# A change to a kernel

A Trainium2 kernel in raw Bass. Each change is traced through the code before it is run; then its result is given, and at the end why.

## The inputs

From the reference program:

~~~python
kernel_name = 'mk_vit_tower_cls_d1_tok_img256_r4_d1f86f'
~~~

The reference program's inputs, by name, type and shape:

~~~text
x: float32 [64, 64, 64, 1]
cls_tok: float32 [1, 1, 64]
L0_tok_p_w: float32 [3, 32]
L0_tok_p_b: float32 [32]
L0_tok_fw1: float32 [4, 32, 32, 12, 12, 2]
L0_tok_fw2: float32 [4, 32, 32, 12, 12, 2]
L0_tok_w_w: float32 [4, 32, 32]
L0_tok_w_b: float32 [4, 32]
L0_tok_bn_g: float32 [4, 32]
L0_tok_bn_b: float32 [4, 32]
L0_tok_q_w: float32 [32, 1]
L0_tok_q_b: float32 [1]
L0_attn_kln_weight: float32 [8, 1, 8]
L0_attn_kln_bias: float32 [8, 1, 8]
L0_attn_vln_weight: float32 [8, 1, 8]
L0_attn_vln_bias: float32 [8, 1, 8]
L0_ffn_router_w: float32 [8, 64]
L0_ffn_w1: float32 [8, 64, 64]
L0_ffn_b1: float32 [8, 64]
L0_ffn_w2: float32 [8, 64, 64]
L0_ffn_b2: float32 [8, 64]
~~~

## The kernel

This version passes the check below. Parts that the changes do not touch are left out, as marked.

~~~python
import numpy as np
import concourse.bass as bass
from concourse import mybir
from contextlib import ExitStack
BATCH, SIDE, CHANNELS, LAYERS = 64, 64, 32, 4
KX_HALF, KY = 12, 12
KX = 2 * KX_HALF
KYH = KY // 2
POSITIONS = SIDE * SIDE
SAMPLES = BATCH * POSITIONS
QUAD = 4
QUADS = BATCH // QUAD
FEATURE_ROWS = 3
PASSES = LAYERS - 1
# ... lines 15 to 19 left out
TOKENS = SIDE + 1
LN_EPS = 1e-5
SLOTS = BATCH // 2 + 1
GRID_LINE = np.linspace(0.0, 1.0, SIDE, dtype=np.float32)
GRID_SPREAD = float(np.mean((GRID_LINE.astype(np.float64) - 0.5) ** 2))
def transform_tables():
    kx = np.concatenate([np.arange(KX_HALF), [-KX_HALF], -np.arange(1, KX_HALF)]).astype(np.float64)
    ky = np.arange(KY, dtype=np.float64)
    pos = np.arange(SIDE, dtype=np.float64)
    ang = 2 * np.pi * np.outer(pos, ky) / SIDE
    fy = np.zeros((2, QUAD, 32, 2, KY, QUAD))
    for half in range(2):
        for j in range(QUAD):
            fy[half, j, :, 0, :, j] = np.cos(ang[half * 32:half * 32 + 32])
            fy[half, j, :, 1, :, j] = -np.sin(ang[half * 32:half * 32 + 32])
    fy = fy.reshape(2, 128, 96).transpose(1, 0, 2)
    fyt = np.zeros((QUAD, 32, 2, 32))
    for half in range(2):
        fyt[:, :, half, 0:KY] = np.cos(ang[half * 32:half * 32 + 32])
        fyt[:, :, half, KY:2 * KY] = -np.sin(ang[half * 32:half * 32 + 32])
    ang = 2 * np.pi * np.outer(pos, kx) / SIDE
    fx = np.zeros((2, SIDE, 2, KX))
    fx[0, :, 0], fx[1, :, 0] = np.cos(ang), np.sin(ang)
    fx[0, :, 1], fx[1, :, 1] = -np.sin(ang), np.cos(ang)
    fx2 = np.zeros((2, 4, 16, 2, 2, 2, 2, KX))
    for tile in range(4):
        for i in range(16):
            h, bb = tile // 2, tile % 2
            g, xx = i // 4, i % 4
            for layout, x in ((0, 16 * tile + i), (1, 16 * g + 8 * h + 4 * bb + xx)):
                for s in range(2):
                    fx2[layout, tile, i, s, :, s] = fx[:, x]
    fx2 = fx2.reshape(2, 128, 192).transpose(1, 0, 2)
    order = (np.arange(4)[:, None] + 4 * np.arange(16)[None, :]).reshape(-1)
    ang = 2 * np.pi * np.outer(kx, pos[order]) / SIDE
    ix = np.zeros((2, KX, 2, SIDE))
    ix[0, :, 0], ix[1, :, 0] = np.cos(ang), -np.sin(ang)
    ix[0, :, 1], ix[1, :, 1] = np.sin(ang), np.cos(ang)
    ix2 = np.zeros((128, 128))
# ... lines 59 to 69 stand in the diff
    grids[1] = GRID_LINE[None, :]
    p = np.arange(128)
    ident = np.eye(128, dtype=np.float32)
    average = (p[:, None] % 32 == p[None, :] % 32).astype(np.float32) / QUAD
    image_of = (p[:, None] // 32 == np.arange(32)[None, :]).astype(np.float32)
    split_rows = (p[:, None] % 64 == np.arange(32)[None, :]).astype(np.float32)
    head = np.arange(64) // HEAD_DIM
    heads = (head[:, None] == head[None, :]).astype(np.float32) / np.float32(TOKENS)
    heads = np.concatenate([heads, heads])
    sign = np.zeros((128, 1), np.float32)
    sign[0:32], sign[32:64] = 0.5, -0.5
    real = (p < 32).astype(np.float32)[:, None]
    ones = np.ones((128, 1), np.float32)
    line = np.tile(GRID_LINE - np.float32(0.5), (128, 1))
    picks = np.tile(np.repeat(np.eye(EXPERTS, dtype=np.float32), 64, axis=1), (3, 1))
    falling = np.tile(np.arange(EXPERTS, 0, -1, dtype=np.float32), (128, 1))
    return (grids.reshape(FEATURE_ROWS, POSITIONS),
            np.ascontiguousarray(np.concatenate([ident, average, image_of, heads, falling, split_rows, sign, real,
                                                 ones, line], axis=1)), picks)
def tower_kernel(nc, images, p_rows, p_cols, mode_w, conv_w, conv_t, layer_cols, q_cols, cls_tok, head_rows,
                 router_t, w1_t, b1_cols, w2_rows, b2_rows, fy_d, fx_d, fyt_d, fx2_d, ix_d, iy_d, grids_d, masks_d,
# ... lines 91 to 97 left out
    dram = lambda name, shape: nc.dram_tensor(name, shape, fp32, kind="Internal").ap()
    maps_d = dram("maps", [PASSES, QUADS, 128, POSITIONS])
    mixed_d = dram("mixed_modes", [2 * KX, KYH, CHANNELS, 2 * BATCH])
    half_d = dram("half_inverse", [KY * 2, 4, 16, BATCH * CHANNELS])
    proj_d = dram("projected_modes", [4, KY * KX_HALF * BATCH])
    line_d = dram("projected_half", [KY * 2, 4, 16, BATCH])
    tok_d = dram("token_maps", [BATCH, 8, 512])
    ctx = ExitStack()
    with ctx:
        def sem(name):
            return ctx.enter_context(nc.semaphore(name))
        def sems(name, n=2):
            return [sem(f"{name}{i}") for i in range(n)]
# ... lines 111 to 117 left out
        ps = ctx.enter_context(nc.psum_tensor("ps", [128, 8, 512], fp32))
        view = lambda at, n: arena[:, at:at + n]
        A_MODES = 0
        A_RING = A_MODES + BATCH * KY * KX_HALF
# ... lines 122 to 137 left out
        gtile = [t.rearrange("p (x n) -> p x n", x=16) for t in xhalf]
# ... lines 139 to 141 left out
        last_modes = view(A_G, KY * 768).rearrange("p (y n) -> p y n", y=KY)
# ... lines 143 to 145 left out
        spect = view(A_G, 576)
        expand = view(A_G + 576, BATCH * CHANNELS)
        expconv = view(A_G + 576 + BATCH * CHANNELS, BATCH // 2 * CHANNELS)
        first_stage = [view(at, 8 * 576).rearrange("p (q n) -> p q n", q=8) for at in (A_STAGE, A_OUT)]
        feats = [inputs_r[:, u * POSITIONS:(u + 1) * POSITIONS] for u in range(2)]
        exphigh, explow = small_r[:, 0:1024], small_r[:, 1024:2048]
        packed = view(A_RING, 2560)
        kx_last = view(A_RING + 2560, 768)
        x_last = view(A_RING, 768)
        g_last = view(A_RING + 3328, 1024).rearrange("p (x b) -> p x b", x=16)
        lines = view(A_RING, 2048)
        stream = [*h_out, *h_in, view(A_MODES, POSITIONS), view(A_MODES + POSITIONS, POSITIONS)]
        top = [A_SMALL]
        def take(n):
            top[0] += n
            return view(top[0] - n, n)
        fy = take(192).rearrange("p (h n) -> p h n", h=2)
        fx = take(48)
# ... lines 164 to 170 stand in the diff
        head_mask, falling, split_rows = masks[:, 288:352], masks[:, 352:360], masks[:, 360:392]
        sign, real, ones, line = masks[:, 392:393], masks[:, 393:394], masks[:, 394:395], masks[:, 395:459]
        conv_all = take(128 * (LAYERS + 1))
        wbd = [conv_all[:, 128 * l:128 * l + 128] for l in range(LAYERS)]
        wbd_t = conv_all[:, 128 * LAYERS:]
        lcols = [take(3) for _ in range(LAYERS)]
        qcols = take(2)
        p0, prow = take(32), take(32)
        pcol = take(4)
        prt = take(128)
        p0c, prc = take(32), take(32)
        sums_x2 = take(64)
        sums_oo, sums_ox = take(KY), take(KY)
        weighed = take(KY)
        gam = take(3)
        gam_all = take(6)
        by_x, by_y, junk_x, junk_y = (take(64) for _ in range(4))
        first_row, junk_row = take(64), take(64)
        cols2 = take(2)
        (x2_sum, m_sum, pair_sum, zero_sum, r1, r2, r3, mean, var, root, inv, t2, t4, qp, q4, qbias, eps_col,
         skip_sum, square_sum, unused, f1, f2, f3, f4) = (take(1) for _ in range(24))
        scale = [take(1) for _ in range(LAYERS)]
        shift = [take(1) for _ in range(LAYERS)]
        placed = take(124)
        mode_q = take(32)
        hrows = take(256)
# ... lines 197 to 199 left out
        layer_in = sem("layer_in")
        tables_in, late_in, zeroed, grids_in = sem("tables_in"), sem("late_in"), sem("zeroed"), sem("grids_in")
        img_turned, part_full, spect_full = sem("img_turned"), sem("part_full"), sem("spect_full")
        part_a, part_v, spect_a, spect_v = sem("part_a"), sem("part_v"), sem("spect_a"), sem("spect_v")
        exp_ready, prt_ready, prod_full, conv_exp = sem("exp_ready"), sem("prt_ready"), sem("prod_full"), sem("conv_exp")
        exp_high, exp_low = sem("exp_high"), sem("exp_low")
        squared, gam_ready, gam_full, gam_read = sem("squared"), sem("gam_ready"), sem("gam_full"), sem("gam_read")
        spread_full_0, spread_ev_0 = sem("first_full"), sems("first_ev")
        first_st = sem("first_st")
        f_in, f_high, f_low = sems("f_in"), sem("f_high"), sem("f_low")
        modes_st = sems("modes_st")
        w_in, signed = sems("w_in", RING), sem("signed")
        mix_full, mix_ev, mix_sq = sem("mix_full"), sem("mix_ev"), sem("mix_sq")
        x2_full, x2_ev = sem("x2_full"), sem("x2_ev")
        mix_st, kx_in = sems("mix_st"), sems("kx_in")
        ix_full, ix_ev, ix_st, ix_head = sem("ix_full"), sems("ix_ev"), sems("ix_st"), sem("ix_head")
        cols_ready, cols_full, var_ready, root_ready = (sem("cols_ready"), sem("cols_full"), sem("var_ready"),
                                                        sem("root_ready"))
        norm_ready = sem("norm_ready")
# ... lines 219 to 224 stand in the diff
        q_ready, q_full, q_read = sem("q_ready"), sem("q_full"), sem("q_read")
        z_ready = sem("z_ready")
        pm_full, pm_ev, pm_st = sem("pm_full"), sem("pm_ev"), sem("pm_st")
        kl_in, xl_full, xl_ev, xl_st, gl_in = sem("kl_in"), sem("xl_full"), sem("xl_ev"), sem("xl_st"), sem("gl_in")
        stream_in, fin_full = sems("stream_in", 6), sem("fin_full")
        bank_full, bank_ev, line_st = sem("bank_full"), sem("bank_ev"), sem("line_st")
        vchain = sem("vchain")
        COLS = SLOTS * DIM
        MAPS = (BATCH // 2) * DIM
        TCOLS = SLOTS * 128
        as_slots = lambda t: t.rearrange("p (s d) -> p s d", d=DIM)
        as_heads = lambda t: t.rearrange("p (g d) -> p g d", d=HEAD_DIM)
        top[0] = A_P
        h0, n1, dev, sq, kk, vk, hsum = (take(COLS) for _ in range(7))
        pick = take(256).bitcast(bf16)
        b2p = [take(DIM // 2).bitcast(bf16) for _ in range(3)]
        assert top[0] <= A_SMALL
        top[0] = 0
        n1t = take(TCOLS)
        hid = [n1t] + [take(TCOLS) for _ in range(EXPERTS // 2 - 1)]
        combt = take(TCOLS // 2).bitcast(bf16)
# ... lines 246 to 266 left out
        tok_in, cls_in = sem("tok_in"), sem("cls_in")
        ln_sum, ln_root = sem("ln_sum"), sem("ln_root")
        n1_ready, kv_ready = sem("n1_ready"), sem("kv_ready")
        n2_ready = sem("n2_ready")
        job_full = sems("job_full")
        job_ev = sems("job_ev")
        n2_high = sem("n2_high")
        parted = sem("parted")
        exp_out = sem("exp_out")
        spread_full, spread_ev = sem("spread_full"), sem("spread_ev")
        split_ready = sem("split_ready")
        out_ready = sem("out_ready")
        stored = sem("stored")
# ... lines 280 to 299 left out
        def sync_late_constants(sp):
            for i in range(2):
                rows = slice(64 * i, 64 * i + 64)
                sp.dma_start(router[rows], router_t).then_inc(tok_in, 16)
                sp.dma_start(w1[rows].rearrange("p (e f) -> p e f", e=EXPERTS), w1_t).then_inc(tok_in, 16)
# ... lines 305 to 324 left out
        def spans(a, n):
            return slice(a, a + n), slice(HEADS * a, HEADS * (a + n))
# ... lines 327 to 336 left out
        def scalar_tokens(act):
            def evac(k, dst, rows, width):
                wait_full(act, k)
                src = ps[0:rows, bank(k):bank(k) + 4, :].rearrange("p b n -> p (b n)")[:, 0:width]
# ... lines 341 to 355 left out
            def gelu(p):
                for i, (at, n) in enumerate(PARTS):
# ... lines 358 to 368 left out
        def tensor_tokens(pe):
            def begin(k):
                pe.wait_ge(job_ev[k % 2], k // 2)
            def cols(k, rows, width):
                return ps[rows, bank(k):bank(k) + 4, :].rearrange("p b n -> p (b n)")[:, 0:width]
            def turn(k, tiles, source, rows):
                begin(k)
                for i, t in enumerate(tiles):
                    last = nc.tensor.transpose(cols(k, rows, 2048)[:, 128 * i:128 * i + 128], source[:, t, :],
# ... lines 378 to 380 left out
            low, high = slice(0, 64), slice(64, 128)
# ... lines 382 to 384 left out
            for k, tiles in zip((J_N1T, J_N1T2, J_N1C), groups):
                turn(k, tiles, as_slots(n1), low)
# ... lines 387 to 391 left out
            for e, k in ((0, J_KV), (1, J_KV2)):
                begin(k)
                rows = slice(64 * e, 64 * e + 64)
                for t in range(BATCH // 2):
                    last = nc.tensor.matmul(cols(k, low, 2048)[:, 64 * t:64 * t + 64], k3[rows, t, :],
                                            v3[rows, t, :], start=True, stop=True)
                last.then_inc(job_full[k % 2], 1)
            for k, tiles in ((J_ATT, groups[0]), (J_ATT2, groups[1])):
                for e in range(2):
# ... lines 401 to 403 left out
                    for i, t in enumerate(tiles):
                        last = nc.tensor.matmul(cols(k, slice(64 * e, 64 * e + 64), 2048)[:, 64 * i:64 * i + 64],
# ... lines 406 to 419 left out
            for i, (k, tiles) in enumerate(zip((J_N2T, J_N2T2, J_N2C), groups)):
                pe.wait_ge(n2_ready, i + 1)
                begin(k)
                for j, t in enumerate(tiles):
                    for rows in (low, high):
                        last = nc.tensor.matmul(cols(k, rows, 2048)[:, 128 * j:128 * j + 128], as_slots(n2)[:, t, :],
# ... lines 426 to 431 left out
            for t in range(SLOTS):
                for i, part in enumerate((rth, rtl)):
                    last = nc.tensor.matmul(cols(J_LOG, slice(0, 128), 264)[:, 8 * t:8 * t + 8],
                                            n2r[:, 128 * t:128 * t + 128], part, start=(i == 0), stop=(i == 1))
            last.then_inc(job_full[J_LOG % 2], 1)
            def up(p):
                for i, (at, n) in enumerate(PARTS):
                    k = J_UP + 3 * p + i
                    begin(k)
                    for j, part in enumerate((w1h, w1l)):
# ... lines 442 to 449 left out
            for i, tiles in enumerate(groups):
                turn(J_CT + i, tiles, comb3, slice(0, 24))
            for i in range(3):
                wait_evacuated(pe, J_CT + i)
            def second_layer(k, step, c, width, parts, first, last_one):
                weights, tokens = step
                for i, (at, n) in enumerate(parts):
# ... lines 457 to 464 left out
            for p in range(EXPERTS // 2):
                for j, (at, n) in enumerate(SPREAD):
# ... lines 467 to 475 left out
                    if j < 4:
                        if p == 0:
                            for i, bias in enumerate(biases):
# ... lines 479 to 486 left out
            for i, step in enumerate(biases + experts):
# ... lines 488 to 490 left out
            for c in range(16):
                last = nc.tensor.transpose(cols(J_OUT + 2, slice(0, 128), 2048)[:, 128 * c:128 * c + 128],
# ... lines 493 to 495 left out
            nc.tensor.transpose(cols(J_OUT + 3, slice(0, 128), 64), outt[0:64, 2048:2176], ident[0:64, 0:64])\
                .then_inc(job_full[(J_OUT + 3) % 2], 1)
        def vector_first_norms(dve, link, a, n, k):
            sl, hd = spans(a, n)
            at = slice(DIM * a, DIM * (a + n))
# ... lines 501 to 532 left out
        def vector_chain(dve, links):
# ... lines 534 to 537 left out
            for i, (a, n) in enumerate(NORMED):
# ... lines 539 to 544 left out
            dve.wait_ge(fin_full, QUADS)
# ... lines 546 to 561 left out
            def last_norm(i, a, n):
                x3, d3, q3 = (as_slots(t)[:, a:a + n, :] for t in (h1, dev, sq))
                at = slice(DIM * a, DIM * (a + n))
# ... lines 565 to 589 left out
            for i, (k, (at, n)) in enumerate(zip((J_N2T, J_N2T2, J_N2C), PARTS)):
# ... lines 591 to 643 left out
            for p in range(EXPERTS // 2):
                for j, (at, n) in enumerate(SPREAD):
# ... lines 646 to 654 left out
            for i in range(2):
                here = slice(1024 * i, 1024 * i + 1024)
# ... lines 657 to 661 left out
        def layout(l):
            return l % 2
        SETS = {}
        order = []
        for q in range(QUADS + 1):
            for h in range(2):
                if q < QUADS:
# ... lines 669 to 671 left out
        for i, key in enumerate(order):
# ... lines 673 to 676 left out
        def quad_of(l, q):
            return QUADS * l + q
        def slot_use(l, q):
            return QUADS // 2 * l + q // 2
        def mode_of(l, ky):
            return KY * l + ky
        def stores_before(l):
            return 16 * QUADS * l
        def mix_order(l):
            steps = []
            for p in range(KYH):
                steps += [("mix", 2 * p), ("mix", 2 * p + 1)]
                if p and l < PASSES and p < KYH - 1:
                    steps.append(("inverse", p - 1))
            if l < PASSES:
                steps += [("sums", 0), ("inverse", KYH - 2), ("norm", 0), ("inverse", KYH - 1)]
            else:
                steps += [("sums", 0), ("norm", 0)]
# ... lines 695 to 700 stand in the diff
        block = ctx.enter_context(nc.Block())
        @block.sync
        def _(sp):
            for dst, src in ((img[0:BATCH, :], images), (fy.rearrange("p h n -> p (h n)"), fy_d), (fx, fx_d),
                             (masks, masks_d), (p0, p_rows[0:1, :].broadcast_to([128, 32]))):
                sp.dma_start(dst, src).then_inc(tables_in, 16)
            for j in range(QUAD):
                sp.dma_start(pcol[32 * j:32 * j + 32, :], p_cols).then_inc(tables_in, 16)
            sp.wait_ge(zeroed, 4)
            for row in (BATCH, 96):
                sp.dma_start(img[row:row + FEATURE_ROWS, :], grids_d).then_inc(grids_in, 16)
            sp.dma_start(prow[BATCH:BATCH + FEATURE_ROWS, :], p_rows[1:4, :]).then_inc(grids_in, 16)
            def features(u):
                for row in (0, 64):
                    sp.dma_start(img[row:row + 32, :], images[32 * u:32 * u + 32, :]).then_inc(f_in[u], 16)
            sp.wait_ge(img_turned, 1)
            sp.wait_ge(gam_ready, 1)
            sp.wait_ge(squared, 1)
# ... lines 719 to 732 left out
            def store_columns(ky, a, b, done):
                sp.dma_start(half_d[2 * ky:2 * ky + 2].rearrange("r x g n -> (r x g) n")[:, a:b],
# ... lines 735 to 742 left out
                                     .rearrange("o (k n) -> o k n", n=2 * BATCH)).then_inc(mix_st[p % 2], 16)
            def bring_back(l, p):
                sp.wait_ge(mix_st[p % 2], 64 * (KYH // 2 * l + p // 2 + 1))
                if p >= 2:
                    sp.wait_ge(ix_full, 2 * mode_of(l, 2 * (p - 2) + 1) + 2)
                for h in range(2):
                    sp.dma_start(kxin[p % 2][64 * h:64 * h + 48].rearrange("k (o n) -> k o n", o=16),
                                 mixed_d[:, p, 16 * h:16 * h + 16, :]).then_inc(kx_in[p % 2], 16)
            def store_inverse(l, ky):
                for g in range(2):
                    sp.wait_ge(ix_ev[g], mode_of(l, ky) + 1)
                if ky < KY - 1:
                    store_columns(ky, 0, 2048, ix_st[ky % 2])
                else:
                    store_columns(ky, 0, HEAD, ix_head)
            def input_load(l, q, h):
                sp.dma_start(half(h_in[q % 2], h), maps_d[l - 1, q, :, 2048 * h:2048 * h + 2048])\
# ... lines 760 to 766 stand in the diff
                    store_modes(l, p)
                    if p == 0 and l:
                        for q in range(2):
                            sp.wait_ge(map_st[q], stores_before(l))
                            for h in range(2):
                                input_load(l, q, h)
                    bring_back(l, p)
                    if p:
                        for ky in (2 * p - 2, 2 * p - 1):
                            store_inverse(l, ky)
                for ky in (KY - 2, KY - 1):
                    store_inverse(l, ky)
                sp.wait_ge(ix_st[0], 16 * KYH * (l + 1))
                sp.wait_ge(ix_st[1], 16 * (KYH * (l + 1) - 1))
                sp.wait_ge(ix_head, 16 * (l + 1))
                g_load(0)
                store_columns(KY - 1, HEAD, 2048, ix_st[1])
                sp.wait_ge(ix_st[1], 16 * KYH * (l + 1))
                g_load(1)
            def layer_pass(l):
                for q in range(QUADS):
                    for h in range(2):
                        for pair in range(2):
                            sp.wait_ge(a_free[pair], set_of(l, "out", q, h) + 1)
                        if l < PASSES - 1 or q < QUADS - 2:
                            sp.dma_start(maps_d[l, q, :, 2048 * h:2048 * h + 2048], half(h_out[q % 2], h))\
                              .then_inc(map_st[q % 2], 16)
                        if l and q + 2 < QUADS:
                            input_load(l, q + 2, h)
                    if q + 2 < QUADS:
                        g_load(q + 2)
            for l in range(PASSES):
                mix(l)
                layer_pass(l)
            FIRST = (QUADS - 2, QUADS - 1)
            CONSUMED = [*FIRST, *range(QUADS - 2)]
            def stream_load(k):
                sp.dma_start(stream[k % 6], maps_d[PASSES - 1, CONSUMED[k]]).then_inc(stream_in[k % 6], 16)
            for s in range(2):
                sp.wait_ge(map_st[s], stores_before(PASSES) - 32)
            for pair in range(2):
                sp.wait_ge(a_full[pair], PER_PASS * PASSES)
            stream_load(2)
            stream_load(3)
            sp.wait_ge(x2_full, mode_of(LAYERS - 1, KY - 1) + 1)
# ... lines 812 to 815 left out
            for k in range(6, QUADS):
                sp.wait_ge(fin_full, k - 5)
                stream_load(k)
            sp.wait_ge(fin_full, QUADS)
# ... lines 820 to 824 left out
                      .then_inc(line_st, 16)
            sp.wait_ge(line_st, 16 * 8)
            for c in range(len(GROUPS)):
                group_load(sp, c)
            sync_tokens(sp)
        @block.gpsimd
        def _(pool):
            def weights(l, ky):
                pool.dma_start(ring[ky % RING].rearrange("p k n -> p (k n)"), mode_w[l, ky])\
                    .then_inc(w_in[ky % RING], 16)
            def negate(l, ky):
                pool.wait_ge(w_in[ky % RING], 16 * (KY // RING * l + ky // RING + 1))
                for m in range(2):
                    w = ring[ky % RING][64 * m + 32:64 * m + 64, :, 0:32]
                    nc.gpsimd.tensor_scalar(w, w, -1.0, None, ALU.mult).then_inc(signed, 1)
            pool.wait_ge(zeroed, 3)
            for l in range(LAYERS):
                for j in range(QUAD):
# ... lines 843 to 849 stand in the diff
            for j in range(QUAD):
                pool.dma_start(wbd_t[32 * j:32 * j + 32, 32 * j:32 * j + 32], conv_t).then_inc(layer_in, 16)
            pool.dma_start(hrows.rearrange("p (a d) -> p a d", a=4),
                           head_rows.unsqueeze(0).broadcast_to([128, 4, DIM])).then_inc(late_in, 16)
            for ky in range(RING):
                weights(0, ky)
            for s in range(2):
                pool.wait_ge(spread_ev_0[s], 4)
            for j in range(QUAD):
                for r in range(2):
                    for m in range(2):
                        at = 144 * (2 * r + m)
                        dst = modes_run[64 * m + 32 * r:64 * m + 32 * r + 32, 0:32]\
                            .rearrange("p (q j) t n -> p j q (t n)", j=QUAD)[:, j]
                        pool.dma_start(dst, first_stage[0][32 * j:32 * j + 32, :, at:at + 144])\
                            .then_inc(modes_st[0], 16)
            for ky in range(RING):
                negate(0, ky)
            def place(l, batch):
                pool.wait_ge(xs_ev, 2 * quad_of(l, 4 * batch + 3) + 2)
                if batch == 0:
                    pool.wait_ge(x2_full, mode_of(l, KY - 1) + 1)
# ... lines 872 to 880 left out
            for l in range(LAYERS):
                for ky in range(KY):
                    pool.wait_ge(mix_full, mode_of(l, ky) + 1)
                    if ky + RING < KY:
# ... lines 885 to 887 left out
                    else:
                        if ky + RING == KY:
                            negate(l, KY - 1)
                        if l + 1 < LAYERS:
                            weights(l + 1, ky + RING - KY)
                if l + 1 < LAYERS:
                    for ky in range(RING):
                        negate(l + 1, ky)
                    for batch in range(QUADS // 4):
                        place(l, batch)
            pool.wait_ge(pm_ev, 1)
            for k in range(4):
                pool.dma_start(proj_d[:, 0:8192].rearrange("i (b k n) -> k i b n", k=4, n=512)[k],
                               packed[32 * k:32 * k + 4, 0:2048].rearrange("i (b n) -> i b n", n=512))\
                    .then_inc(pm_st, 16)
            pool.wait_ge(pm_ev, 2)
            for k in range(2):
                pool.dma_start(proj_d[:, 8192 + 512 * k:8704 + 512 * k], packed[32 * k:32 * k + 4, 2048:2560])\
                    .then_inc(pm_st, 16)
            pool.wait_ge(pm_st, 16 * 6)
            for i in range(4):
                m, ri = i // 2, i % 2
                row = 24 * ri + 12 * m
                pool.dma_start(kx_last[row:row + 12].rearrange("k (y b) -> k y b", b=BATCH),
                               proj_d[i].rearrange("(y k b) -> k y b", y=KY, k=KX_HALF)).then_inc(kl_in, 16)
            pool.wait_ge(xl_ev, 1)
            pool.dma_start(line_d.rearrange("(y r) x g b -> (r x g) y b", r=2),
# ... lines 915 to 921 stand in the diff
            act.wait_ge(zeroed, 5)
            nc.scalar.activation(inputs[0:BATCH, 0:POSITIONS], img[0:BATCH], ACT.Square, accum_out=square_sum[0:BATCH])\
                .then_inc(squared, 1)
            for h in range(2):
                act.wait_ge(part_full, h + 1)
                for ri in range(2):
                    src = ps[0:64, 2 * h:2 * h + 2, 0:384].rearrange("p b (c n) -> p n b c", c=4)
                    last = nc.scalar.copy(part[64 * ri:64 * ri + 64, :, 16 * h:16 * h + 16:2]
                                          .rearrange("p k (b c) -> p k b c", c=4), src[:, 48 * ri:48 * ri + 48])
                last.then_inc(part_a, 1)
            by_run = spect.rearrange("p (a t y k) -> p t y a k", a=4, t=2, y=KYH)
            def spect_part(copy, h):
                src = ps[:, 4 + h, 0:288].rearrange("p (y t a k) -> p t y a k", t=2, a=4, k=KX_HALF)
                for t in range(2):
                    last = copy(by_run[:, t, 3 * h:3 * h + 3], src[:, t])
                return last
            act.wait_ge(spect_full, 1)
            spect_part(nc.scalar.copy, 0).then_inc(spect_a, 1)
# ... lines 940 to 942 left out
            for q in range(0, QUADS, 2):
# ... lines 944 to 952 left out
            def mixed_target(l, ky):
                if l < PASSES:
                    return mixed[ky // 2 % 2].rearrange("p (h k e b) -> p e h k b", h=2, e=2, b=BATCH)[:, ky % 2]
                return last_modes[:, ky].rearrange("p (h k b) -> p h k b", h=2, b=BATCH)
            def mix(l):
                for what, n in mix_order(l):
                    if what == "mix":
                        i = mode_of(l, n)
                        act.wait_ge(mix_full, i + 1)
                        if n >= 4 and l < PASSES:
# ... lines 963 to 965 left out
                        if n == 0 and 0 < l < PASSES:
                            for s in range(2):
                                act.wait_ge(map_st[s], stores_before(l))
                            act.wait_ge(h_turned, 2 * QUADS * l)
# ... lines 970 to 987 left out
            def relu(l, q, h):
                if q >= 2:
                    act.wait_ge(map_st[q % 2], 32 * slot_use(l, q))
                    act.wait_ge(h_turned, 2 * quad_of(l, q - 2) + 2)
                for pair in range(2):
                    act.wait_ge(a_full[pair], set_of(l, "out", q, h) + 1)
# ... lines 994 to 996 left out
            def square(l, q, h):
                for pair in range(2):
                    act.wait_ge(a_full[pair], set_of(l, "next", q, h) + 1)
# ... lines 1000 to 1003 left out
            def modes_evac(l, q, b):
# ... lines 1005 to 1007 left out
                act.wait_ge(xs_full, 2 * quad_of(l, q) + b + 1)
# ... lines 1009 to 1011 left out
            for l in range(PASSES):
                mix(l)
                act.wait_ge(norm_ready, l + 1)
                for q in range(QUADS + 1):
                    if q < QUADS:
# ... lines 1017 to 1019 left out
                    if q < QUADS:
# ... lines 1021 to 1033 left out
            for g in range(4):
                act.wait_ge(bank_full, g + 1)
# ... lines 1036 to 1043 left out
        def _(pe):
# ... lines 1045 to 1047 left out
            for h in range(2):
                for d in range(8 * h, 8 * h + 8):
                    for yh in range(2):
                        last = nc.tensor.matmul(ps[:, d // 4, 96 * (d % 4):96 * (d % 4) + 96],
                                                blocks[:, yh, d], fy[:, yh, :], start=(yh == 0), stop=(yh == 1))
# ... lines 1053 to 1055 left out
            for ky in range(KY):
                last = nc.tensor.matmul(ps[:, 4 + ky // 6, 48 * (ky % 6):48 * (ky % 6) + 48],
                                        part[:, 4 * ky:4 * ky + 4, :].rearrange("p j c -> p (j c)"), fx,
# ... lines 1059 to 1074 left out
            for q in range(QUADS):
# ... lines 1076 to 1082 left out
            def mode_products(l, ky):
# ... lines 1084 to 1088 left out
                for turn in range(2):
                    for k in range(6):
                        for m in range(2):
                            bank_k = (turn + m) % 2
                            kk_ = 6 * bank_k + k
                            rows = slice(64 * m, 64 * m + 64)
                            last = nc.tensor.matmul(ps[rows, 2 * s + bank_k, 64 * k:64 * k + 64], w[rows, kk_, :],
                                                    modes[rows, :, t, y, kk_], start=True, stop=True)
                    if turn:
# ... lines 1098 to 1100 left out
                    for m in range(2):
                        b = (turn + m) % 2
                        rows = slice(64 * m, 64 * m + 64)
                        last = nc.tensor.matmul(ps[rows, 4 + b, 0:384], wbd[l][rows, 64 * m:64 * m + 64],
                                                modes[rows, :, t, y, 6 * b:6 * b + 6].rearrange("p b k -> p k b"),
                                                start=True, stop=True)
                last.then_inc(x2_full, 1)
            def inverse(l, p):
                pe.wait_ge(kx_in[p % 2], 32 * (KYH // 2 * l + p // 2 + 1))
                rows = kxin[p % 2].rearrange("k (o e b) -> k e o b", e=2, b=BATCH)
                for e in range(2):
                    i = mode_of(l, 2 * p + e)
                    for g in range(2):
                        pe.wait_ge(ix_ev[1 - g], i + g)
                        for h in range(2):
                            last = nc.tensor.matmul(ps[:, 6 + h, :], ix[64 * h:64 * h + 48, :],
                                                    rows[64 * h:64 * h + 48, e, :, 32 * g:32 * g + 32], start=True,
# ... lines 1118 to 1122 left out
            def mix(l):
# ... lines 1124 to 1127 left out
                else:
# ... lines 1129 to 1131 left out
                    pe.wait_ge(xs_ev, 2 * QUADS * l)
# ... lines 1133 to 1139 left out
            def free_pair(l, kind, q, h, pair):
                if SETS[kind, q, h]:
                    pe.wait_ge(a_free[pair], set_of(l, kind, q, h))
                else:
                    pe.wait_ge(mix_sq, mode_of(l, KY - 1) + 1)
            def blocks32(w, source, h, pair, last_one):
                for x in range(4):
                    for r in (2 * pair, 2 * pair + 1):
                        rows = slice(32 * r, 32 * r + 32)
                        at = 2048 * h + 512 * x
                        last = nc.tensor.matmul(ps[32 * x:32 * x + 32, r, :], w[rows, 32 * r:32 * r + 32],
                                                source[rows, at:at + 512], start=True, stop=last_one)
                return last
            def out_set(l, q, h):
                s = q % 2
                if l:
                    pe.wait_ge(ld[s][h], 16 * (slot_use(l - 1, q) + 1))
                if l:
                    for pair in range(2):
                        free_pair(l, "out", q, h, pair)
                        blocks32(wbd[l], h_in[s], h, pair, False)
                else:
                    for pair in range(2):
                        free_pair(l, "out", q, h, pair)
                    if q in (0, 8) and h == 0:
                        pe.wait_ge(exp_low, 1)
                        pe.wait_ge(f_low, q // 8 + 1)
                    for i, w in enumerate((exphigh, explow)):
                        for g in range(4):
                            at = 1024 * g + 512 * h
                            nc.tensor.matmul(ps[:, g, :], w[:, 128 * (q % 8):128 * (q % 8) + 128],
# ... lines 1171 to 1189 stand in the diff
                    blocks32(wbd[l + 1], h_out[q % 2], h, pair, True).then_inc(a_full[pair], 1)
            def y_transform(l, q, yh):
                n = quad_of(l, q)
                pe.wait_ge(h_turned, 2 * n + 2)
                if n:
                    pe.wait_ge(xs_ev, 2 * n)
                    pe.wait_ge(y_turned, 2 * n)
                for x in range(4):
                    for r in range(4):
                        rows = slice(32 * r, 32 * r + 32)
                        here = turned[rows, 2048 * yh:2048 * yh + 2048]
                        if layout(l):
                            src = here.rearrange("p (h j e x c) -> p h e x j c", h=2, j=4, e=2, c=32)[:, x // 2, x % 2]
                        else:
                            src = here.rearrange("p (h g n) -> p g h n", h=2, g=4)[:, x]
                        last = nc.tensor.matmul(ps[32 * x:32 * x + 32, 4 + r, :], fyt[rows, yh, :], src,
                                                start=(yh == 0), stop=(yh == 1))
                if yh:
                    last.then_inc(y_full, 1)
            def x_transform(l, q, b):
                pe.wait_ge(y_turned, 2 * quad_of(l, q) + 2)
                for y in range(3 * b, 3 * b + 3):
                    for r in range(2):
                        for t in range(2):
                            ky = 2 * y + t
                            at = 64 * (KY * r + ky)
                            last = nc.tensor.matmul(ps[64 * t:64 * t + 64, 4 + b, 96 * (y - 3 * b):96 * (y - 3 * b) + 96],
                                                    spectra[:, at:at + 64], fx2[:, layout(l), r, :], start=(r == 0),
                                                    stop=(r == 1))
                last.then_inc(xs_full, 1)
            for l in range(PASSES):
                mix(l)
                for q in range(QUADS + 1):
                    if q < QUADS:
# ... lines 1224 to 1228 left out
                    if q < QUADS:
# ... lines 1230 to 1249 left out
            last.then_inc(pm_full, 1)
            pe.wait_ge(z_ready, 1)
            CONSUMED = [QUADS - 2, QUADS - 1, *range(QUADS - 2)]
            for k, q in enumerate(CONSUMED):
                if k >= 2:
                    pe.wait_ge(stream_in[k % 6], 16 * ((k - 2) // 6 + 1 if k % 6 >= 2 else k // 6))
                for g in range(4):
                    for h in range(2):
                        at = 2048 * h + 512 * g
                        last = nc.tensor.matmul(ps[64 * h:64 * h + 64, g, :], placed[:, 60 - 4 * q:124 - 4 * q],
                                                stream[k % 6][:, at:at + 512], start=(k == 0), stop=False)
                last.then_inc(fin_full, 1)
                if k == 5:
                    pe.wait_ge(kl_in, 64)
                    pe.wait_ge(pm_ev, 2)
                    for b in range(2):
                        last = nc.tensor.matmul(ps[:, 5 + b, 0:384], ix[0:48, :], kx_last[0:48, 384 * b:384 * b + 384],
# ... lines 1267 to 1279 stand in the diff
            links = [0]
            def link(ins):
                links[0] += 1
                ins.then_inc(vchain, 1)
                dve.wait_ge(vchain, links[0])
            tt, ts, stt = nc.vector.tensor_tensor, nc.vector.tensor_scalar, nc.vector.scalar_tensor_tensor
            ttr = nc.vector.tensor_tensor_reduce
            nc.vector.memset(img[64:128, :], 0.0).then_inc(zeroed, 1)
            nc.vector.memset(prow, 0.0).then_inc(zeroed, 1)
            nc.vector.memset(conv_all, 0.0).then_inc(zeroed, 1)
            nc.vector.memset(prt, 0.0).then_inc(zeroed, 1)
            nc.vector.memset(eps_col, BN_EPS).then_inc(zeroed, 1)
            link(nc.vector.memset(placed, 0.0))
            link(nc.vector.memset(pair_sum, 0.0))
            dve.wait_ge(tables_in, 16 * 9)
            dve.wait_ge(grids_in, 48)
            dve.wait_ge(zeroed, 5)
            nc.vector.transpose(first_map.rearrange("p (h c x) -> p x h c", h=2, x=SIDE),
                                img.rearrange("p (x h y) -> p x h y", h=2, x=SIDE)).then_inc(img_turned, 1)
# ... lines 1299 to 1312 left out
            x3 = img[0:BATCH].rearrange("p (x y) -> p x y", y=SIDE)
# ... lines 1314 to 1339 left out
            for q in range(1, QUADS, 2):
# ... lines 1341 to 1363 left out
            def of_mode(l, ky):
                if l < PASSES:
                    return mixed[ky // 2 % 2].rearrange("p (h k e b) -> p e h k b", h=2, e=2, b=BATCH)[:, ky % 2]
                return last_modes[:, ky].rearrange("p (h k b) -> p h k b", h=2, b=BATCH)
            def mode_sums(l, ky):
# ... lines 1369 to 1372 left out
                if ky == 0:
                    buf = spectra if l < PASSES else turned
# ... lines 1375 to 1398 left out
            def norm_sums(l):
                dve.wait_ge(mix_sq, mode_of(l, KY - 1) + 1)
                dve.wait_ge(x2_ev, mode_of(l, KY - 1) + 1)
# ... lines 1402 to 1404 left out
                link(nc.vector.reduce_sum(r1, weighed[:, 1:KY], AX.X))
# ... lines 1406 to 1441 left out
            def turn_map(l, q, h):
                n = quad_of(l, q)
# ... lines 1444 to 1450 left out
            def turn_spectra(l, q):
                n = quad_of(l, q)
# ... lines 1453 to 1455 left out
                for e in range(2):
                    if layout(l):
# ... lines 1458 to 1463 left out
            for l in range(PASSES):
                mix(l)
                for q in range(QUADS + 1):
                    if q:
                        turn_spectra(l, q - 1)
                    if q < QUADS:
# ... lines 1470 to 1483 left out
INPUTS = ["images", "p_rows", "p_cols", "mode_w", "conv_w", "conv_t", "layer_cols", "q_cols", "cls_tok", "head_rows",
          "router_t", "w1_t", "b1_cols", "w2_rows", "b2_rows", "fy", "fx", "fyt", "fx2", "ix", "iy", "grids", "masks",
          "picks"]
def laid_out(x, cls_tok, L0_tok_p_w, L0_tok_p_b, L0_tok_fw1, L0_tok_fw2, L0_tok_w_w, L0_tok_w_b, L0_tok_bn_g,
# ... lines 1488 to 1490 left out
    p_rows = np.concatenate([a(L0_tok_p_w), a(L0_tok_p_b).reshape(1, -1)])
    falling = [0, *range(KX_HALF - 1, 0, -1)]
    f = np.stack([a(L0_tok_fw1), a(L0_tok_fw2)[:, :, :, falling]])
    f = f.transpose(1, 5, 0, 2, 4, 6, 3)
    mode_w = np.stack([f, f[:, :, :, :, :, ::-1]], axis=3).reshape(LAYERS, KY, 128, KX_HALF * 64)
    cols = np.stack([a(L0_tok_w_b), a(L0_tok_bn_g), a(L0_tok_bn_b)], axis=2)
    layer_cols = np.tile(cols, (1, QUAD, 1))
    q_cols = np.stack([np.tile(a(L0_tok_q_w)[:, 0], QUAD), np.tile(a(L0_tok_q_b), 128)], axis=1)
    head_rows = np.stack([a(v).reshape(-1) for v in
                          (L0_attn_kln_weight, L0_attn_kln_bias, L0_attn_vln_weight, L0_attn_vln_bias)])
    fy, fx, fyt, fx2, ix, iy = transform_tables()
    grids, masks, picks = shape_tables()
    return {
        "images": a(x).reshape(BATCH, POSITIONS), "p_rows": p_rows, "p_cols": p_rows.T, "mode_w": mode_w,
        "conv_w": a(L0_tok_w_w), "conv_t": a(L0_tok_w_w)[LAYERS - 1].T, "layer_cols": layer_cols, "q_cols": q_cols,
        "cls_tok": a(cls_tok).reshape(1, DIM),
        "head_rows": head_rows, "router_t": a(L0_ffn_router_w).T, "w1_t": a(L0_ffn_w1).transpose(1, 0, 2),
        "b1_cols": a(L0_ffn_b1).reshape(EXPERTS // 2, 128).T, "w2_rows": a(L0_ffn_w2).reshape(EXPERTS // 2, 128, DIM)
        .transpose(1, 0, 2), "b2_rows": a(L0_ffn_b2), "fy": fy, "fx": fx, "fyt": fyt, "fx2": fx2, "ix": ix, "iy": iy,
# ... lines 1510 to 1517 left out
        array = np.ascontiguousarray(laid[name])
# ... lines 1519 to 1524 left out
~~~

## The check

Each version is built for the chip and then run in the instruction-level simulator with its race detector on. The run must end, and the outputs must be finite and agree with the reference within bounds. A version can fail by a data race, a semaphore race, a deadlock, NaN or inf, wrong values, a read of memory that it has not written, or a refusal by the build. The simulator fills memory that was never written with NaN and refuses most reads of bytes that still belong to an earlier tile.

## Change 1, to the kernel above

~~~diff
--- before.py
+++ after.py
@@ -59,11 +59,12 @@
     ix2[0:48] = ix2[64:112] = (ix / SIDE).reshape(48, 128)
     ang = 2 * np.pi * np.outer(ky, pos) / SIDE
     weight = np.where(ky == 0, 1.0, 2.0)[:, None] / SIDE
-    iy = np.zeros((4, KY, 2, 4, SIDE))
-    for x in range(4):
-        iy[x, :, 0, x], iy[x, :, 1, x] = weight * np.cos(ang), -weight * np.sin(ang)
+    iy = np.zeros((2, 64, 2, SIDE))
+    for x in range(2):
+        rows = np.stack([weight * np.cos(ang), -weight * np.sin(ang)], axis=1).reshape(2 * KY, SIDE)
+        iy[:, 2 * KY * x:2 * KY * x + 2 * KY, x] = rows
     table = lambda a, rows: np.ascontiguousarray(a.reshape(rows, -1), dtype=np.float32)
-    return (table(fy, 128), table(fx, 128), table(fyt, 128), table(fx2, 128), table(ix2, 128), table(iy, 96))
+    return (table(fy, 128), table(fx, 128), table(fyt, 128), table(fx2, 128), table(ix2, 128), table(iy, 128))
 def shape_tables():
     grids = np.ones((FEATURE_ROWS, SIDE, SIDE), np.float32)
     grids[0] = GRID_LINE[:, None]
@@ -164,7 +165,7 @@
         fyt = take(64).rearrange("p (h n) -> p h n", h=2)
         fx2 = take(384).rearrange("p (l r n) -> p l r n", l=2, r=2)
         ix = take(128)
-        iy = take(256)
+        iy = take(128)
         MASKS = 128 + 128 + 32 + 64 + 8 + 32 + 3 + 64
         masks = take(MASKS)
         ident, average, image_of = masks[:, 0:128], masks[:, 128:256], masks[:, 256:288]
@@ -219,6 +220,7 @@
         ld = [sems("ld_a"), sems("ld_b")]
         g_in = sems("g_in")
         map_st = sems("map_st")
+        turn_done = sem("turn_done")
         a_full, a_free = sems("a_full"), sems("a_free")
         h_turned, y_full, y_turned = sem("h_turned"), sem("y_full"), sem("y_turned")
         xs_full, xs_ev = sem("xs_full"), sem("xs_ev")
@@ -695,6 +697,10 @@
             return steps
         def staged(l, batch):
             return (1 if batch % 2 == 0 else 0) + 2 * l + batch // 2
+        def tile_rows(x):
+            at = 64 * (x // 2) + 24 * (x % 2)
+            return slice(at, at + 24)
+        TURNS = (((0, 0), (1, 1)), ((0, 2), (1, 3)), ((0, 1), (1, 0)), ((0, 3), (1, 2)))
         def inverse_evac(copy, ky, g):
             return copy(xhalf[ky % 2].rearrange("p (g b h o) -> p g h b o", g=2, h=2, o=16)[:, g],
                         ps[:, 6:8, :].rearrange("p h (o b) -> p h b o", o=16))
@@ -760,7 +766,7 @@
                   .then_inc(ld[q % 2][h], 16)
             def g_load(q):
                 for x in range(4):
-                    sp.dma_start(gtile[q % 2][24 * x:24 * x + 24], half_d[:, x, :, 128 * q:128 * q + 128])\
+                    sp.dma_start(gtile[q % 2][tile_rows(x)], half_d[:, x, :, 128 * q:128 * q + 128])\
                       .then_inc(g_in[q % 2], 16)
             def mix(l):
                 for p in range(KYH):
@@ -843,7 +849,7 @@
                     pool.dma_start(wbd[l][32 * j:32 * j + 32, 32 * j:32 * j + 32], conv_w[l]).then_inc(layer_in, 16)
                 if l == 0:
                     for dst, src in ((fyt.rearrange("p h n -> p (h n)"), fyt_d),
-                                     (fx2.rearrange("p l r n -> p (l r n)"), fx2_d), (ix, ix_d), (iy[0:96, :], iy_d),
+                                     (fx2.rearrange("p l r n -> p (l r n)"), fx2_d), (ix, ix_d), (iy, iy_d),
                                      (qcols, q_cols)):
                         pool.dma_start(dst, src).then_inc(layer_in, 16)
                 pool.dma_start(lcols[l], layer_cols[l]).then_inc(layer_in, 16)
@@ -915,7 +921,7 @@
                            x_last.rearrange("p (y b) -> p y b", b=BATCH)).then_inc(xl_st, 16)
             pool.wait_ge(xl_st, 16)
             for x in range(4):
-                pool.dma_start(g_last[24 * x:24 * x + 24], line_d[:, x]).then_inc(gl_in, 16)
+                pool.dma_start(g_last[tile_rows(x)], line_d[:, x]).then_inc(gl_in, 16)
         @block.scalar
         def _(act):
             act.wait_ge(tables_in, 16 * 9)
@@ -1171,19 +1177,22 @@
                                              feats[q // 8][:, at:at + 512], start=(i == 0), stop=False)
                 if h == 0:
                     pe.wait_ge(g_in[s], 64 * (slot_use(l, q) + 1))
-                for b in range(4):
+                for i, turn in enumerate(TURNS):
+                    if i >= 2:
+                        pe.wait_ge(turn_done, 2 * (2 * quad_of(l, q) + h) + i - 1)
                     for n in range(2):
-                        if layout(l):
-                            for x in range(4):
-                                last = nc.tensor.matmul(ps[32 * x:32 * x + 32, b, 256 * n:256 * n + 256],
-                                                        gtile[s][0:96, 4 * x + 2 * h + n, 32 * b:32 * b + 32],
-                                                        iy[0:96, :], start=False, stop=(n == 1))
-                        else:
-                            last = nc.tensor.matmul(ps[:, b, 256 * n:256 * n + 256],
-                                                    gtile[s][0:96, 4 * b + 2 * h + n, :], iy[0:96, :], start=False,
-                                                    stop=(n == 1))
-                    if b % 2:
-                        last.then_inc(a_full[b // 2], 1)
+                        for half_x, b in turn:
+                            rows = slice(64 * half_x, 64 * half_x + 48)
+                            at = 256 * n + 128 * half_x
+                            if layout(l):
+                                for x in range(4):
+                                    last = nc.tensor.matmul(ps[32 * x:32 * x + 32, b, at:at + 128],
+                                                            gtile[s][rows, 4 * x + 2 * h + n, 32 * b:32 * b + 32],
+                                                            iy[rows, :], start=False, stop=(i >= 2 and n == 1))
+                            else:
+                                last = nc.tensor.matmul(ps[:, b, at:at + 128], gtile[s][rows, 4 * b + 2 * h + n, :],
+                                                        iy[rows, :], start=False, stop=(i >= 2 and n == 1))
+                    last.then_inc(a_full[i - 2] if i >= 2 else turn_done, 1)
             def next_set(l, q, h):
                 for pair in range(2):
                     free_pair(l, "next", q, h, pair)
@@ -1267,13 +1276,18 @@
                                                 start=True, stop=True)
                     last.then_inc(xl_full, 1)
             pe.wait_ge(gl_in, 64)
-            for g in range(4):
-                for h in range(2):
-                    for n in range(2):
-                        last = nc.tensor.matmul(ps[64 * h:64 * h + 64, g, 256 * n:256 * n + 256],
-                                                g_last[0:96, 4 * g + 2 * h + n, :], iy[0:96, :], start=False,
-                                                stop=(n == 1))
-                last.then_inc(bank_full, 1)
+            for i, turn in enumerate(TURNS):
+                if i >= 2:
+                    pe.wait_ge(turn_done, 4 * QUADS * PASSES + i - 1)
+                for n in range(2):
+                    for half_x, g in turn:
+                        rows = slice(64 * half_x, 64 * half_x + 48)
+                        at = 256 * n + 128 * half_x
+                        for h in range(2):
+                            last = nc.tensor.matmul(ps[64 * h:64 * h + 64, g, at:at + 128],
+                                                    g_last[rows, 4 * g + 2 * h + n, :], iy[rows, :], start=False,
+                                                    stop=(i >= 2 and n == 1))
+                last.then_inc(bank_full if i >= 2 else turn_done, 2 if i >= 2 else 1)
             tensor_tokens(pe)
         @block.vector
         def _(dve):
~~~

### Trace

1. The diff in order.
 - `iy` host table: (4, KY, 2, 4, SIDE), 96x256, becomes (2, 64, 2, SIDE), 128x128.
 - `iy = take(256)` becomes `take(128)`.
 - New semaphore `turn_done`.
 - New `tile_rows` and `TURNS`.
 - `g_load` writes `gtile` at rows 0, 24, 64, 88.
 - The pool loads all 128 rows of `iy`.
 - `g_last` uses the same rows.
 - `out_set`: K=96, N=256 matmuls into banks 0-3 become K=48, N=128 matmuls from two row halves, in four turns; `a_full` moves to turns 2 and 3.
 - Final inverse: the same change; `bank_full` is raised by 2 twice.

2. Table values. For x = 0, rows 0-23 and 64-87 hold the weights in column block 0; for x = 1, rows 24-47 and 88-111 hold them in block 1. `np.stack(..., axis=1).reshape(24, SIDE)` orders rows (ky, part), as the old `iy[x, :, 0/1]` did. `half_d` has KY * 2 rows in that order. Image row x lands at `256n + 128*(x//2) + 64*(x%2)`, which is the old `256n + 64x`. The values agree. Rows 48-63 and 112-127 are zero and are not read, since `rows` spans 48.

3. Who writes the new rows 96-111? `tile_rows(3)` is 88-111. In `gtile` all four `g_load` DMAs write their 24 rows, and PE waits `64 * (slot_use + 1)`. The earlier contents are `xhalf`, whose evacuation and `store_columns` already span 128 rows. `g_load(0)` waits for the `ix_st[0]` stores and `g_load(1)` for `ix_st[1]`. Reuse for q+2 follows `a_free` for both pairs and both halves. These waits are not limited to 96 rows, so the shift is covered.

4. `g_last` occupies columns 3328-4351 of the ring region, beyond `packed` and `kx_last` (ending at 3328). Its DMAs follow `xl_st`, which follows the last projections and the whole weight use. PE waits `gl_in` 64. Closed.

5. `iy` is loaded under `layer_in` with the same DMA count. `take(128)` frees space, so no sum is needed.

6. Operands. lhsT and rhs both start at 0 or 64. Outputs start at 0/32/64/96 with M=32 (layout 1), at 0 with M=128 (layout 0), or at 64h with M=64. Each is a legal start by the Trainium skill's TensorE page, and 128 fp32 columns stay in one bank.

7. `turn_done` counts. Each set adds 2 (turns 0 and 1). l=0, q=0, h=0: waits are 1 and 2. h=1: base 2, waits 3 and 4. Middle, l=1, q=5, h=1: quad_of is 21, base 86, waits 87 and 88. Last, l=2, q=15, h=1: quad_of is 47, base 190, waits 191 and 192. Final section: 4 * 16 * 3 = 192, waits 193 and 194. PE alone raises and waits on it, and the turns it waits for are issued earlier, so no hang.

8. Do `a_full` and `bank_full` cover both banks? Turn 2 finishes banks 1 and 0, turn 3 banks 3 and 2. The increment sits on the last matmul; the skill's TensorE page says matmuls, concurrent ones included, complete in program order. Reader g waits `bank_full` g + 1: after turn 2 the value is 2, releasing banks 0 and 1; after turn 3 it is 4. An increment of 2 departs from the Trainium skill's overview, which has compute semaphores step by 1; no printed line shows the builder refusing it, and a small risk stays open.

9. Accumulation. All new matmuls use `start=False` over columns that `start=True` already covered (`blocks32` or the `exphigh` matmul, `fin_full` at the end). Bits are per quadrant and column, so the reordering changes only rounding. Every bank and written quadrant gets a `stop` in turn 2 or 3.

10. Row tiles. Turn 0 writes bank 0 from rows 0-47 and bank 1 from rows 64-111. Turn 2 swaps them after turn 0 is complete, and turn 3 swaps banks 2 and 3 after turn 1. Within the turns the two halves never meet unguarded in a bank.

11. What stands before turn 0? For l=0 it is `w[:, ...]` with full K, occupying all rows. The final section follows `placed` matmuls, also full K. For l >= 1 it is `blocks32`, where bank r is written from `rows = slice(32 * r, 32 * r + 32)`. Bank 1 is thus written from rows 32-63, and turn 0 then writes bank 1 from rows 64-111, into the same quadrants. Bank 2 is written from rows 64-95, and turn 1 then writes it from rows 0-47. The row groups are disjoint in both cases.

12. Is there a wait between them? Between `blocks32` pair 0 and turn 0 stand only `free_pair` (`a_free`, or `mix_sq` for the first set of a pass, an older evacuation) and `g_in` (a DMA). Neither is raised by the `blocks32` matmuls: in `out_set` its result has no `then_inc`. Turn 1 has no wait at all. `turn_done` is waited only from i=2. The old K=96 matmul used rows 0-95, overlapping r = 0, 1, 2 and sharing the fourth row group in a full-height tile, so different small row tiles did not face each other.

13. Does queue order close it? Bank 1's r=1 matmul is followed by eight r=2,3 matmuls that occupy rows 64-127 before turn 0 can use them, so physical overlap looks unlikely. Bank 2's r=2, x=3 matmul is followed by turn 0, whose half 1 needs the same rows. That is a timing argument. The skill's PSUM page says different row tiles may not access one bank at once and that software must synchronize them; its measured collision is within one tiling mode, and these are mixed 32-row and 64-row tiles.

14. Comparison inside the printed code: `mode_products` swaps row halves between banks, but writes partitions 64m from rows 64m, so quadrants differ. `inverse` binds half h to bank 6 + h. The other printed K<128 writers do not show this disjoint-row, same-quadrant pattern without a wait between.

15. Weighing. Values, counts, loads and waits toward readers hold. The open faults are the unsynchronized change of row tile from `blocks32` to turns 0 and 1 in layers 1 and 2 (banks 1 and 2), and more weakly the increment of 2. A detector that accepts FIFO timing would let the version through; one that demands a semaphore across row tiles would report a PSUM conflict at l=1. The forecast leans slightly to that conflict.

Verdict before the run: it fails with a data race (chance of passing: 46 in 100).

### Result

The version passed the check.

## Why change 1 passed

A near version failed with a data race:

~~~text
PsumBankConflict: PSUM bank conflict (core 0): PE WRITE(ps) and the earlier PE WRITE(ps) both use PSUM bank 1, partitions 0-31, and nothing orders them: the earlier instruction is PE instruction #477 and engine PE is only synchronized with PE instructions through #465. PSUM collision: two Tensor Engine matmuls from different row tiles (stationary operands at SBUF partitions 64 and 0, tiling mode 64x128) write the same PSUM bank quadrant (partitions 0-127 and 0-127) without ordering. The PE array runs different row tiles of one tiling mode concurrently; on trn2 this is NRT error 1004 (PSUM_COLLISION) at 4 or more fp32 columns per matmul and silently wrong sums at 1-2 columns.
[cut]
~~~

From that version to this one:

~~~diff
--- before.py
+++ after.py
@@ -221,4 +221,5 @@
         g_in = sems("g_in")
         map_st = sems("map_st")
+        turn_done = sem("turn_done")
         a_full, a_free = sems("a_full"), sems("a_free")
         h_turned, y_full, y_turned = sem("h_turned"), sem("y_full"), sem("y_turned")
@@ -1178,4 +1179,6 @@
                     pe.wait_ge(g_in[s], 64 * (slot_use(l, q) + 1))
                 for i, turn in enumerate(TURNS):
+                    if i >= 2:
+                        pe.wait_ge(turn_done, 2 * (2 * quad_of(l, q) + h) + i - 1)
                     for n in range(2):
                         for half_x, b in turn:
@@ -1186,10 +1189,9 @@
                                     last = nc.tensor.matmul(ps[32 * x:32 * x + 32, b, at:at + 128],
                                                             gtile[s][rows, 4 * x + 2 * h + n, 32 * b:32 * b + 32],
-                                                            iy[rows, :], start=False, stop=(i >= 2))
+                                                            iy[rows, :], start=False, stop=(i >= 2 and n == 1))
                             else:
                                 last = nc.tensor.matmul(ps[:, b, at:at + 128], gtile[s][rows, 4 * b + 2 * h + n, :],
-                                                        iy[rows, :], start=False, stop=(i >= 2))
-                    if i >= 2:
-                        last.then_inc(a_full[i - 2], 1)
+                                                        iy[rows, :], start=False, stop=(i >= 2 and n == 1))
+                    last.then_inc(a_full[i - 2] if i >= 2 else turn_done, 1)
             def next_set(l, q, h):
                 for pair in range(2):
@@ -1276,4 +1278,6 @@
             pe.wait_ge(gl_in, 64)
             for i, turn in enumerate(TURNS):
+                if i >= 2:
+                    pe.wait_ge(turn_done, 4 * QUADS * PASSES + i - 1)
                 for n in range(2):
                     for half_x, g in turn:
@@ -1283,7 +1287,6 @@
                             last = nc.tensor.matmul(ps[64 * h:64 * h + 64, g, at:at + 128],
                                                     g_last[rows, 4 * g + 2 * h + n, :], iy[rows, :], start=False,
-                                                    stop=(i >= 2))
-                if i >= 2:
-                    last.then_inc(bank_full, 2)
+                                                    stop=(i >= 2 and n == 1))
+                last.then_inc(bank_full if i >= 2 else turn_done, 2 if i >= 2 else 1)
             tensor_tokens(pe)
         @block.vector
~~~

The easiest place to break was the second visit to a bank from the other row half. In `TURNS`, bank 1 is written from rows 64-111 in turn 0 and from rows 0-47 in turn 2; banks 0, 2 and 3 swap likewise. The line `pe.wait_ge(turn_done, 2 * (2 * quad_of(l, q) + h) + i - 1)` holds turn 2 until turn 0 has completed and turn 3 until turn 1 has; `last.then_inc(a_full[i - 2] if i >= 2 else turn_done, 1)` supplies the counts. The last inverse has the same pair, starting from 192.

The near version lacks these lines. Its message names bank 1, stationary operands at partitions 64 and 0 and tiling mode 64x128, which fits turn 0 against turn 2. Outputs on partitions 0-127 fit only the `else` branch, since the layout 1 outputs have 32 partitions and those of the last inverse 64; which set it was is not printed. The deciding rule, in the message and in the skill's PSUM page, is that different row tiles of one tiling mode may not write one bank and quadrant unordered.

The message speaks of "different row tiles of one tiling mode". The 32-row `blocks32` matmuls before turns 0 and 1 are another mode, and the checker did not report them. Whether the chip tolerates that handover was not run.

The trace in hindsight. Step 10 had the real hazard and its closure. Step 15 then set it aside for the handover of steps 11 and 12, assuming that a checker might demand a semaphore between tiles of different modes. Step 13 had already noted that the measured collision is "within one tiling mode"; `blocks32` uses 32-row operands and the turns 48 rows, in a 64-row tile, so that condition is not met.

Step 12 also calls the old K=96 matmul a shield because of row overlap; that was reasoning. Step 14 holds: `blocks32` too writes bank r only from row group r, which keeps the banks apart within one mode. Step 8 left the increment of 2 open; the build and run accepted it, and the near version already had `last.then_inc(bank_full, 2)`. The skill says that compute semaphores go by 1, so the chip's view of that is not run.

To carry over. When a matmul is split into row tiles that each visit the same PSUM bank and quadrant, check that a wait that covers the first tile's last matmul there, or an explicit drain, comes before the other tile of that mode writes there.
